# A change to a kernel

A Trainium2 kernel in raw Bass. Each change is traced through the code before it is run; then its result is given, and at the end why.

## The inputs

From the reference program:

~~~python
kernel_name = 'mk_seq_preln_d2_jaxref_r8_c606b5'
~~~

The reference program's inputs, by name, type and shape:

~~~text
L0_attn_data: float32 [4, 256, 512]
L0_attn_weight: float32 [512, 512]
L0_attn_mask: int32 [512, 512]
L0_ffn_weight_int4: int8 [512, 256]
L0_ffn_weight_scale: float16 []
L0_ffn_bias: float16 [512]
L1_attn_codes_attn: int32 [4, 512, 512]
L1_attn_scales_attn: float32 [4, 512, 8]
L1_attn_codes_gu: int32 [2, 1792, 512]
L1_attn_scales_gu: float32 [2, 1792, 8]
L1_attn_codes_down: int32 [512, 1792]
L1_attn_scales_down: float32 [512, 28]
L1_attn_lora_A_h: float32 [6, 16, 512]
L1_attn_lora_A_down: float32 [16, 1792]
L1_attn_lora_B_attn: float32 [4, 512, 16]
L1_attn_lora_B_gu: float32 [2, 1792, 16]
L1_attn_lora_B_down: float32 [512, 16]
L1_ffn_w_gate: float32 [1376, 512]
L1_ffn_w_up: float32 [1376, 512]
L1_ffn_w_down: float32 [512, 1376]
L1_ffn_mlp_output_scale: float32 [512]
L1_ffn_lr_A: float32 [512, 64]
L1_ffn_lr_B: float32 [64, 512]
L1_ffn_up_reorder_index: int32 [512]
L1_ffn_down_reorder_index: int32 [1376]
~~~

## The kernel

This version passes the check below. Parts that the changes do not touch are left out, as marked.

~~~python
from contextlib import ExitStack
import itertools
import numpy as np
import concourse.bass as bass
from concourse import mybir
F32, F32R, F16 = mybir.dt.float32, mybir.dt.float32r, mybir.dt.float16
BF16 = mybir.dt.bfloat16
I8, I32, U32 = mybir.dt.int8, mybir.dt.int32, mybir.dt.uint32
ALU = mybir.AluOpType
ACT = mybir.ActivationFunctionType
AX, AXY = mybir.AxisListType.X, mybir.AxisListType.XY
P = 128
D = 512
T = 1024
NT = T // P
KD = D // P
HT = T // 2
FI = 1792
NG = FI // 256
FF = 1376
NFT = (FF + P - 1) // P
RANK = 16
FP4_BLOCK = 16
KEPT = 128
LR = 64
EPS = 1e-5
NF4_SHIFT = 4096.0
LEAST_LARGE = 1.5 * 2.0 ** 22
# ... lines 29 to 32 left out
HITS, FALLS, RISES = 0, 1, 2
LOOK_ORDER = (HITS, FALLS, RISES)
HIT_VALUE = RISES + 2
HIT_CODES = (0, 1, 14, 15)
PE_LOWS = 3
MASK_LOWS = 2
LOW_IN_TURNS = (2, 3, 6, 7)
LATER_SUMS = {("h", 0, 1): 6, ("h", 0, 2): 7, ("h", 1, 0): 4, ("h", 1, 1): 5}
MORE_HOTS = 24
ACT_FALLS = 20
def act_falls(t):
    return t >= ACT_FALLS
def split_done(ln, n):
    return ("act", "tlow", ln, n) if ln < PE_LOWS else ("dve", "tdiff", ln, n)
def hot_ring(t):
    return "hot" if t < MORE_HOTS else "hot8"
FALLING = ((6, 252 / 256, 0), (5, 17 / 256, 0), (4, 103 / 256, -7), (3, 299 / 512, -21))
RISING = ((8, 92 / 256, 105 / 256, 0), (9, 83 / 256, 103 / 256, 0), (10, 121 / 256, 252 / 256, -19),
          (12, 291 / 256, 797 / 256, -10))
PARTS = {HITS: 1, FALLS: 2, RISES: 2}
def two_factors(value):
    ones = 1.0 + np.arange(1024.0) / 1024.0
    others = np.float16(value / ones)
    i = np.argmin(np.abs(others.astype(np.float64) * ones - value))
    return ones[i], others[i]
def nf4_tables():
    codes = np.arange(16.0)
# ... lines 60 to 93 left out
def constants():
    ident = np.eye(P, dtype=np.float32)
    groups = np.kron(np.eye(4, dtype=np.float32), np.ones((32, 32), np.float32))
    channel = np.arange(D, dtype=np.float32).reshape(KD, P).T.copy()
    levels, diag = nf4_tables()
    return {"c_ident": ident, "c_groups": groups, "c_channel": channel, "c_levels": levels, "c_diag": diag}
CU = 2
INT4_RATE = 0.6
EARLY_RATE = 0.7
ATT_RATE = 0.5
NF4_RATE = 0.43
MAX_RATE = 1.0
FP4_RATE = 0.8
CHUNKS = [(f, min(512, FF - f)) for f in range(0, FF, 512)]
PER = FF * D // P
GM_PARTS = [(c, min(2 * D, PER - c)) for c in range(0, PER, 2 * D)]
GM_ALL = [(name, i) for name in ("gate", "up", "down") for i in range(len(GM_PARTS))]
HN = NT // 2
AHEAD = tuple((NG - 1, n) for n in range(HN, HN + 3))
SCALED_AT = {(0, 0): (0, 1), (0, 2): (1, HN), (HN - 1, 0): (HN, NT)}
NB_X = (D - KEPT) // FP4_BLOCK
NB_H = FF // FP4_BLOCK
OUTER = {"gate": [4, 4, 3], "up": [4, 4, 3], "down": [KD] * 3}
STREAM = [(name, c) for name in ("gate", "up", "down") for c in range(len(CHUNKS))]
def row_tiles(c):
    f0, w = CHUNKS[c]
    return [(t, min(P, w - t * P)) for t in range((w + P - 1) // P)]
class Plan:
    def __init__(self):
        self.steps, self.nth, self.kinds = [], {}, {}
        self.rings, self.slot, self.freed = {}, {}, {}
        self.dma_sum, self.dma_at = {}, {}
    def note(self, kind, *key):
        self.kinds[kind] = self.kinds.get(kind, 0) + 1
        self.nth[(kind, *key)] = self.kinds[kind]
    def add(self, kind, *key):
        self.note(kind, *key)
        self.steps.append((kind, *key))
    def take(self, ring, size, key, *freed_by):
        users = self.rings.setdefault(ring, [])
        n = len(users)
        self.slot[(ring, key)] = n % size
        self.freed[(ring, key)] = users[n - size] if n >= size else ()
        users.append(freed_by)
    def inherit(self, ring, slots):
        self.rings[ring] = [next((u for i, u in reversed(list(enumerate(self.rings.get(old, [])))) if i % size == slot),
                                 ()) for old, size, slot in slots]
    def sends(self, name, key, n=1):
        self.dma_sum[name] = self.dma_sum.get(name, 0) + 16 * n
        self.dma_at[key] = (name, self.dma_sum[name])
class Side:
    def __init__(self, gen, rate=1.0):
        self.gen, self.rate, self.owed = gen, rate, 0.0
    def step(self):
        self.owed += self.rate
        while self.owed >= 1.0:
            self.owed -= 1.0
            next(self.gen, None)
def weave(main, *sides):
    for _ in main:
        for side in sides:
            side.step()
def drain(gen):
    for _ in gen:
        pass
def nf4_jobs():
    jobs, last_of = [], {}
    for k0 in range(0, KD, CU):
        for p in range(3):
            jobs.append(dict(of=("attn", p), k0=k0, lora="qkv", last=p == 2, fresh=p == 0, after=None))
    for k0 in range(0, KD, CU):
        jobs.append(dict(of=("attn", 3), k0=k0, lora="out", last=True, fresh=True, after=None))
    n_attn = len(jobs)
    def add_gate_up(g):
        for k0 in range(0, KD, CU):
            jobs.append(dict(of=("gu", g), k0=k0, lora=("gu", g), last=True, fresh=True,
                             after=("gu", g - 2, 1) if g >= 2 else ("block", 1 + g)))
        last_of["gu", g] = len(jobs) - 1
    def add_down(g):
        jobs.append(dict(of=("down", g), k0=2 * (g % 2), lora=("down", g), last=True, fresh=True,
                         after=("d", g - 2, 1) if g >= 2 else ("merged",)))
        last_of["down", g] = len(jobs) - 1
# ... lines 176 to 181 left out
def lora_items(jobs):
    sides = {}
    for side in ("left", "right"):
        items, users, in_turn = [], {}, itertools.cycle((("slot", 0), ("slot", 1)))
        for i, j in enumerate(jobs):
# ... lines 187 to 192 left out
            if all(name != it["name"] for it in items):
                place = (kind, j["k0"] // CU if side == "left" else 0) if stays else next(in_turn)
                free = i - 2 if stays else max(users.get(place, 0), i - 2)
                items.append(dict(name=name, side=side, place=place, first=i, split=max(
# ... lines 197 to 204 left out
def make_plan():
    p = Plan()
    jobs, n_attn, last_of = nf4_jobs()
    p.jobs, p.n_attn, p.last_of = jobs, n_attn, last_of
    through, made, unsettled, halved = {None}, [0], [], []
    p.turns = 0
    def turn_bank(key, *freed_by):
        p.take("turn", 2, key, *freed_by)
        p.turns += 1
    def fetch(i):
        p.add("fetch", i)
        p.sends("raw_in", ("raw", i))
    def cast(i):
        p.add("cast", i)
    def ship(i):
        p.add("ship", i)
        p.sends("codes_out", ("codes", i))
    def spread(t):
        if t < CU * len(jobs):
            p.add("spread", t)
            p.sends(f"rep_in{t % 2}", ("rep", t))
    def scales(t):
        if t < CU * len(jobs):
            p.add("scales", t)
            p.sends(f"sc_in{t % 3}", ("sc", t), 1 if jobs[t // CU]["lora"] == "qkv" else 2)
    sides, rests = lora_items(jobs), []
    p.sides = sides
    def lora_load(side, n):
        if n < len(sides[side]):
            p.add("lora_load", side, n)
            p.sends(f"lora_{side}", ("lora", side, n), 2 if sides[side][n]["name"][0] == "qkv" else 3)
    def stacks(i):
        for side, items in sides.items():
            for n, it in enumerate(items):
                if it["split"] == i:
                    p.add("stack", side, n)
                    rests.append((side, n))
    def stack_rests():
        while rests:
            side, n = rests.pop(0)
            p.add("rest", side, n)
            lora_load(side, n + 1)
    def hits(t):
        if t == MORE_HOTS:
            assert ("merge_mm", KD - 1) in p.nth
            p.inherit("hot8", [("hot", 6, i) for i in range(6)])
            p.rings["hot8"] += [(("pe", "merge_mm", KD - 1),)] * 2
        for m in LOOK_ORDER:
            p.add("ramp" if m == RISES or m == FALLS and act_falls(t) else "hit", t, m)
            p.take(hot_ring(t), 6 if t < MORE_HOTS else 8, (t, m), ("pe", "spent", t, m))
    def look(t):
        p.add("look", t)
        for m in LOOK_ORDER:
            p.note("spent", t, m)
    def lora(t):
        if jobs[t // 2]["last"]:
            p.add("lora", t)
            p.note("made", t)
    def assemble(t):
        j = jobs[t // 2]
        p.add("assemble", t)
        p.note("scaled", t)
        if not j["fresh"]:
            p.note("merged", t)
            if not j["last"]:
                p.take("q_out", 2, ("z", t), ("dve", "merged", t))
        if j["last"]:
            unsettled.append(t)
    def high_parts():
        while unsettled:
            p.add("high_part", unsettled[0])
            halved.append(unsettled.pop(0))
    def low_parts():
        while halved:
            p.add("low_part", halved.pop(0))
    def nf4_weights():
        cast(0)
        ship(0)
        fetch(1)
        spread(0)
        p.add("load_rest")
        spread(1)
        for t in range(3):
            scales(t)
        lora_load("left", 0)
        lora_load("right", 0)
        yield
        cast(1)
        ship(1)
        fetch(2)
        stacks(0)
        hits(0)
        yield
        tiles = 2 * len(jobs)
        for t in range(tiles + 1):
            i, u = t // CU, t % CU
            high_parts()
            if u == 0 and i + 2 < len(jobs):
                cast(i + 2)
                if i + 3 < len(jobs):
                    fetch(i + 3)
            if u == 1 and i + 2 < len(jobs):
                ship(i + 2)
            spread(t + 2)
            stack_rests()
            if t < tiles:
                look(t)
            if t:
                assemble(t - 1)
                lora(t - 1)
            low_parts()
            if t + 1 < tiles:
                hits(t + 1)
            if t:
                scales(t + 2)
            if t and u == 0:
                if i > 1:
                    stacks(i - 1)
                made[0] = i
            yield
    nf4 = nf4_weights()
    def until(i, *sides):
        while made[0] <= i:
            assert jobs[made[0]]["after"] in through
            next(nf4)
            if made[0] > i:
                break
            for side in sides:
                side.step()
        if any(t // CU <= i for t in unsettled):
            high_parts()
            low_parts()
    def ready_batches():
        while True:
            if made[0] < len(jobs) and jobs[made[0]]["after"] in through:
                next(nf4, None)
            yield
    ready_nf4 = ready_batches()
    def maxima():
        p.add("idx")
        p.sends("idx_in", "idx", 3)
        def load(n):
            if n < len(GM_ALL):
                p.add("gm_load", *GM_ALL[n])
                p.sends(f"wide_in{n % 2}", ("gm", *GM_ALL[n]))
        load(0)
        load(1)
# ... lines 352 to 359 left out
    def fp4_weights():
        def gather(n):
            if n < len(STREAM):
                name, c = STREAM[n]
                p.add("gather", name, c)
                p.sends(f"gather_in{n % 2}", ("gather", name, c), len(row_tiles(c)) if name == "down" else KD)
        def finish(key):
            p.add("wfinish", *key)
            p.sends(f"q_out{p.slot['q_out', ('w', *key)]}", ("wstored", *key))
        gather(0)
        gather(1)
# ... lines 371 to 374 left out
            def turn(o):
                p.add("wturn", name, c, o)
                turn_bank(("w", name, c, o), ("dve", "wread", name, c, o))
# ... lines 378 to 397 left out
    def stats(ln, n):
        p.add("stats", ln, n)
        if n % HN == HN - 1:
            p.add("var", ln, n // HN)
    def known(ln, half):
        if ("known", ln, half) not in p.nth:
            p.add("known", ln, half)
            p.note("sqrt", ln, half)
    def norm(ln, n):
        known(ln, n // HN)
        p.add("norm", ln, n)
        p.take("ztok", 2, ("norm", ln, n), ("pe", "turn", ln, n))
# ... lines 410 to 434 left out
    def product(blk, n):
        p.add("product", blk, n)
        if blk == 2:
            p.note("biased", n)
        p.take("main", 3, ("product", blk, n), ("dve", "add", blk, n))
        if n == NT - 1:
            through.add(("block", blk))
    def add(blk, n):
        p.add("add", blk, n)
        stats(blk, n)
# ... lines 445 to 451 left out
                    product(*turned)
                if multiplied and multiplied[0]:
                    add(*multiplied)
                added = multiplied if multiplied and multiplied[0] else None
                multiplied, turned = turned, (blk, n)
                if ln == 0 and n < HN // 2:
                    stats(0, HN + 2 * n)
                    stats(0, HN + 2 * n + 1)
                    if n == 1:
                        added = (0, NT - 1)
                yield
    def int4_weights():
        yield
        p.add("int4_wide")
        for low in range(2):
            for t in range(2):
                p.add("int4_mul", low, t)
                yield
    fetch(0)
    p.add("load_x")
    for n in range(NT):
        p.sends(f"x_in{n}", ("x", n))
    p.add("const")
    p.sends("const_in", "const", 3)
    p.add("minus")
    p.add("mask_load")
    for k in range(KD):
        p.sends(f"mask_in{k}", ("mask", k))
    p.sends("groups_in", "groups")
    for k in range(KD):
        p.sends(f"weight_in{k}", ("weight", k))
    next(ready_nf4)
    p.add("int4_load")
    p.sends("int4_in", "int4", 3)
    for n in range(HN):
        stats(0, n)
    p.add("mask_sum")
    known(0, 0)
    p.rings["hot"] = [(), (), (), (("dve", "mask_mul", KD - 1),), (("dve", "mask_sum"),), (("dve", "mask_sum"),)]
    p.add("mask_keep")
    turn_bank("mask", ("dve", "mask_keep"))
    side_max = Side(greatest, MAX_RATE)
    weave(stages(), Side(itertools.chain(int4_weights(), greatest), INT4_RATE), Side(ready_nf4, EARLY_RATE))
    until(n_attn - 1, side_max)
# ... lines 496 to 548 left out
    def turn_early(n):
        p.add("turn", 3, n)
        turn_bank(("ln", 3, n), split_done(3, n))
    def split_early(n):
        p.add("tsplit", 3, n)
        p.add("tdiff", 3, n)
# ... lines 555 to 583 left out
    rows = [[(name, t) for name in ("gate", "up") for t in range(f0 // P, (f0 + w + P - 1) // P)] for f0, w in CHUNKS]
    p.rows = rows
    def fetch_pair(c):
        ring, size = ("row", 3) if c == 0 else ("late", 8)
        def gather_row(i):
            p.add("rowfetch", c, i)
            p.take(ring, size, ("row", c, i), ("pe", "rowturn", c, i))
            p.sends(f"{ring}_in{p.slot[ring, ('row', c, i)]}", ("row", c, i))
        for i in range(min(size, len(rows[c]))):
            gather_row(i)
# ... lines 594 to 604 left out
    def turn4(key, *freed_by):
        p.take("turn4", 4, key, *freed_by)
    def main4(key, *freed_by):
        p.take("main4", 4, key, *freed_by)
    first_fetch = fetch_pair(0)
    for what, g, half in order:
        until(last_of["gu" if what == "gu" else "down", g])
        if (what, g, half) == ("d", NG - 1, 0):
            drain(fp4)
            p.add("perm")
            p.sends("perm_in", "perm", 2)
            p.sends("lr_in", "lr", 2)
            next(first_fetch)
        for i, _ in enumerate((gate_up if what == "gu" else down)(g, half)):
# ... lines 619 to 628 left out
    def norm4_rest():
        yield from range(HN)
        yield None
        yield from norm_turn(3, HN)
        yield None
        yield None
    def permuted():
        turned = multiplied = None
        for n in norm4_rest():
            if turned is not None:
                p.add("pprod", turned)
                main4(("p", turned), ("dve", "ptake", turned))
            if multiplied is not None:
                p.add("ptake", multiplied)
                if multiplied == HN + 1:
                    p.add("rec", "x", 0, 0)
            multiplied, turned = turned, n
            yield
# ... lines 647 to 661 left out
    def turn_bank(key, *freed_by):
        p.turn_in4.add(key)
        turn4(key, *freed_by)
# ... lines 665 to 673 left out
    def low_a(half):
        p.add("low_a", half)
        main4(("la", half), ("dve", "low_take", half))
    def low_b(*tiles):
        for n in tiles:
            p.add("low_b", n)
            (turn4 if n in LOW_IN_TURNS else main4)(("lb", n), ("act", "low_sum", n))
# ... lines 681 to 685 left out
        def multiply(item):
            if item and item[0] == "h":
                p.add("hprod", *item)
                if item[2] == 0:
                    main4(("d", item[1]), ("dve", "fin", item[1]))
# ... lines 691 to 749 left out
    def down_rows(c):
        for ch in range(KD):
            key = ("down", c, ch)
            p.add("drow", c, ch)
            p.take("down", 4, key, ("pe", "drow", c, ch))
            p.sends(f"down_in{p.slot['down', key]}", key)
            turn4(key, ("dve", "drow", c, ch))
            yield
# ... lines 758 to 782 left out
    for n in range(NT):
        p.sends("out_stored", ("out", n))
    return p
class Queue:
    def __init__(self, eng):
        self.eng, self.met = eng, {}
    def wait_ge(self, sem, value):
        if self.met.get(sem, 0) < value:
            self.eng.wait_ge(sem, value)
            self.met[sem] = value
class Steady:
    def __init__(self, queue, sem):
        self.queue, self.sem, self.n = queue, sem, 0
    def up(self, ins):
        ins.then_inc(self.sem, 1)
        self.n += 1
    def wait_ge(self):
        self.queue.wait_ge(self.sem, self.n)
def program(nc, a, out):
    with ExitStack() as ctx:
        build(nc, a, out, ctx)
def build(nc, a, out, ctx):
    plan = make_plan()
    jobs, n_attn, last_of = plan.jobs, plan.n_attn, plan.last_of
    V, S, G, PE, SP = nc.vector, nc.scalar, nc.gpsimd, nc.tensor, nc.sync
    sems = {}
    def sem(name):
        if name not in sems:
            sems[name] = ctx.enter_context(nc.semaphore(name))
        return sems[name]
    def done(engine, kind, *key):
        return sem(f"{kind}_{engine}"), plan.nth[(kind, *key)]
    def landed(key):
        name, value = plan.dma_at[key]
        return sem(name), value
    def dma_sem(key):
        return sem(plan.dma_at[key][0])
    def vacant(ring, key):
        return [landed(m[1]) if m[0] == "dma" else done(*m) for m in plan.freed[(ring, key)]]
    def sb(name, shape, dt, where=ctx):
        return where.enter_context(nc.sbuf_tensor(name, shape, dt))
    banks = [ctx.enter_context(nc.psum_tensor(f"bank{i}", [P, 512], F32)) for i in range(8)]
# ... lines 825 to 834 left out
    q_tmp = [(sb(f"q_a{i}", [P, 512], F32), sb(f"q_m{i}", [P, 512], F32), sb(f"q_c{i}", [P, 32], F32),
              sb(f"q_r{i}", [P, 32], F32)) for i in range(2)]
    q_out = [sb(f"q_d{i}", [P, 512], F32) for i in range(2)]
    up_idx, down_idx = sb("up_idx", [P, KD], I32), sb("down_idx", [P, NFT], I32)
    mscale = sb("mscale", [P, KD], F32)
    gm = sb("gm", [P, len(GM_ALL) + 9], F32)
    x_d, out_d = a["x"].rearrange("(n p) d -> p n d", p=P), out.rearrange("(n p) d -> p n d", p=P)
    scr = {"gate": nc.dram_tensor("gate_dq", [FF, D], F32).ap(), "up": nc.dram_tensor("up_dq", [FF, D], F32).ap(),
           "down": nc.dram_tensor("down_dq", [D, FF], F32).ap()}
    rooms = [nc.dram_tensor(f"codes{i}", [CU, P, 512], F16).ap() for i in range(4)]
    with ExitStack() as early:
        wide_buf = sb("wide_buf", [P, 4 * D], F32, early)
        raw = sb("raw", [P, CU, 512], I32, early)
        c16 = sb("c16", [P, CU, 512], F16, early)
        reps = [sb(f"rep{i}", [P, 4, 512], F16, early) for i in range(2)]
        hots = [sb(f"hot{i}", [P, 4, 512], F16, early) for i in range(6)]
        scales = [sb(f"sc{i}", [P, 512], F32, early) for i in range(3)]
        wsum = [sb(f"wsum{i}", [P, 512], F32, early) for i in range(2)]
        at_h, at_l = sb("at_h", [P, KD, HT], F32R, early), sb("at_l", [P, KD, HT], F32R, early)
        lora_raw = {"left": sb("lora_left", [P, CU * P], F32, early), "right": sb("lora_right", [P, 512], F32, early)}
        lora_slot = {"left": [sb(f"left_slot{i}", [P, CU * P], F32R, early) for i in range(2)],
                     "right": [sb(f"right_slot{i}", [P, 512], F32R, early) for i in range(2)]}
        left_gu = [sb(f"left_gu{i}", [P, CU * P], F32R, early) for i in range(2)]
        right_down = sb("right_down", [P, 512], F32R, early)
        with ExitStack() as first:
            w_out = sb("wo_h", [P, KD, 512], F32R, first), sb("wo_l", [P, KD, 512], F32R, first)
        with ExitStack() as then:
            wide_bufs = wide_buf, sb("wide2", [P, 4 * D], F32, then)
            hots += [sb(f"hot{i}", [P, 4, 512], F16, then) for i in (6, 7)]
    with ExitStack() as late:
        xq_h, xq_l = sb("xq_h", [P, KD, T], F32R, late), sb("xq_l", [P, KD, T], F32R, late)
        hid = sb("hid", [P, NT, FF], F32, late)
        blk = sb("blk", [P, NT, FF // FP4_BLOCK], F32, late)
        gm4 = sb("gm4", [P, 12], F32, late)
        rec = sb("rec", [P, NT, FF // FP4_BLOCK], F32, late)
        row = sb("row", [1, P], F32, late)
        channel = sb("channel", [P, KD], F32, late)
        w_more = sb("w3_h", [P, KD, 512], F32R, late), sb("w3_l", [P, KD, 512], F32R, late)
        w_last = sb("w4_h", [P, 1, 512], F32R, late), sb("w4_l", [P, 1, 512], F32R, late)
    with ExitStack() as end:
        low_sum = sb("low_sum", [P, NT, D], F32, end)
    wraw = wide_buf[:].rearrange("p (k n) -> p k n", k=KD)
    wmask = [hots[4 + k // 2][:].rearrange("p q n -> p (q n)").bitcast(I32)[:, k % 2 * D:(k % 2 + 1) * D]
             for k in range(KD)]
    qkv_rest = w_out[1][0:64, KD - 1, :]
# ... lines 880 to 884 left out
    scale16 = q_tmp[0][0][:, D // 2:D // 2 + 1].bitcast(F16)[:, 0:1]
    packed = q_tmp[0][1][:, 0:D // 2].bitcast(I32)
    w16 = q_tmp[1][1][:, 0:D // 2].bitcast(F16)
    int4_wide = wide_buf[:, 0:2 * D].bitcast(I32)
    nib = wide_buf[:, 2 * D:4 * D].bitcast(I32)
    hs = [(at_h[:, 2 * i:2 * i + 2, :], at_l[:, 2 * i:2 * i + 2, :]) for i in range(2)]
    zp = hid[:].rearrange("p n f -> p (n f)")[:, NT * (FF - D):].rearrange("p (n d) -> p n d", n=NT)
    pf, pi = hid[:, 0, D:2 * D], hid[:, 1, D:2 * D].bitcast(I32)
    perm = [xq_l[:, k, HT:T] for k in range(KD)]
    lrw = hid[:, 2, D:D + KD * LR + D]
# ... lines 895 to 907 left out
    def main(key):
        return banks[plan.slot["main", key]]
    def turn(key):
        if ("turn", key) in plan.slot:
            return banks[3 + plan.slot["turn", key]]
        return banks[(3 + plan.turn4, 5, 6, 4 - plan.turn4)[plan.slot["turn4", key]]]
    def main4(key):
        return banks[(0, 1, 2, 7)[plan.slot["main4", key]]]
    def low_bank(n):
        return turn(("lb", n)) if n in LOW_IN_TURNS else main4(("lb", n))
    def turn_vacant(key):
        return vacant("turn" if ("turn", key) in plan.slot else "turn4", key)
    def tok(n):
        return slice(n * P, (n + 1) * P)
    def half_of(half):
        return slice(half * HT, (half + 1) * HT)
    def weight_of(j):
        what, g = j["of"]
        if what == "attn":
            return w_out if g == 3 else wring[2]
        return wring[g % 2] if what == "gu" else wring[2]
    def weight_vacant(j):
        what, g = j["of"]
        if what == "gu":
            return done("pe", "product", 1 + g, NT - 1) if g < 2 else done("pe", "gu_mm", g - 2, 1, 1, 1)
        if what == "down":
            return done("pe", "dn_mm", g - 2, NT - 1) if g >= 2 else done("pe", "merge_mm", KD - 1)
        return None
    def masked(k):
        return done("pool", "mask_low", k) if k < MASK_LOWS else done("dve", "mask_rest", k)
    def x_settled(ln, n):
        if ln == 0:
            return landed(("x", n))
        return done("dve", "dn_add", NG - 1, n) if ln == 3 else done("dve", "add", ln, n)
    def plain(j):
        return j["lora"] == "qkv"
    def o_bank(half, o):
        return main(("o", half, o)) if o != 3 * (1 - half) else turn(("o", half, o))
    def codes_of(j):
        what, g = j["of"]
        k0 = j["k0"]
        if what == "attn":
            return a["codes_attn_t"][g][k0 * P:(k0 + CU) * P, :]
        if what == "gu":
            return a["codes_gu_t"][g][k0 * P:(k0 + CU) * P, :]
        return a["codes_down_t"][256 * g:256 * g + 256, :]
    def scales_of(t):
        j, u = jobs[t // CU], t % CU
        what, g = j["of"]
        k = j["k0"] + u
        if plain(j):
            return a["scales_qkv"][g][k * P:(k + 1) * P, :]
        if what == "down":
            return a["scales_down_t"][4 * g + 2 * u:4 * g + 2 * u + 2, :]
        return (a["scales_out_t"] if what == "attn" else a["scales_gu_t"][g])[2 * k:2 * k + 2, :]
    def look_bank(t):
        return banks[5 + t % 3]
    def codes_in_place(t):
        return reps[t % 2][:]
    def lora_rows(it):
        return (64, 2 * 64) if it["name"][0] == "qkv" else (32, 3 * 32)
    def lora_source(it):
        kind, side = it["name"][0], it["side"]
        if kind == "qkv":
            return a["lora_b_qkv"][:, it["name"][1] * P:(it["name"][1] + CU) * P] if side == "left" else a["lora_a_qkv"]
        if kind == "out":
            return a["lora_a_out"][:, it["name"][1] * P:(it["name"][1] + CU) * P] if side == "left" else a["lora_b_out"]
        if kind == "gu":
            return a["lora_a_gu"][:, it["name"][1] * P:(it["name"][1] + CU) * P]
        if kind == "down":
            return a["lora_b_down"]
        what, g = kind
        return a["lora_b_gu"][g] if what == "gu" else a["lora_a_down"][:, 256 * g:256 * g + 256]
    def lora_at(it):
        if it["place"][0] == "slot":
            return lora_slot[it["side"]][it["place"][1]]
        return left_gu[it["place"][1]] if it["side"] == "left" else right_down
    def lora_part(it):
        if it["name"][0] == "qkv":
            return slice(64, 128)
        return slice(32, 64) if it["side"] == "left" else slice(64, 96)
    def pass3(psum, lh, ll, rh, rl, first, last, **kw):
        PE.matmul(psum, lh, rh, start=first, stop=False, **kw)
        PE.matmul(psum, lh, rl, start=False, stop=False, **kw)
        return PE.matmul(psum, ll, rh, start=False, stop=last, **kw)
    def weights_end(queue):
        queue.wait_ge(*done("pe", "spent", 2 * len(jobs) - 1, LOOK_ORDER[-1]))
        queue.wait_ge(*done("pe", "made", 2 * len(jobs) - 1))
        queue.wait_ge(*done("dve", "made", 2 * len(jobs) - 1))
    def phase_ends(queue):
        queue.wait_ge(*done("pe", "dn_mm", NG - 1, NT - 1))
        queue.wait_ge(*done("pe", "wturn", "down", len(CHUNKS) - 1, KD - 1))
        weights_end(queue)
        queue.wait_ge(*done("act", "cast", len(jobs) - 1))
        for name in ("gate", "up", "down"):
            for c in range(len(CHUNKS)):
                for o in range(OUTER[name][c]):
                    queue.wait_ge(*landed(("wstored", name, c, o)))
    def fp4_source(item):
        kind, n, c = item
        if kind == "x":
            return zp[:, n, :], D, D - KEPT, blk[:, n, 0:NB_X], rec[:, n, 0:NB_X]
        f0, w = CHUNKS[c]
        nq = w if c < len(CHUNKS) - 1 else w - KEPT
        b0, b1 = f0 // FP4_BLOCK, (f0 + nq) // FP4_BLOCK
        return hid[:, n, f0:f0 + w], w, nq, blk[:, n, b0:b1], rec[:, n, b0:b1]
    def split_runs(tiles):
        return [(0, sum(nr == P for _, nr in tiles), P)] + [(t, t + 1, nr) for t, nr in tiles if nr < P]
    def turned_view(bank, nr, lo, hi):
        return bank[0:nr, lo * P:hi * P].rearrange("p (k c) -> p k c", c=P)
    def quant_place(item, part, nr, lo, hi):
        kind, n, c = item
        if kind == "x":
            return (xq_h, xq_l)[part][:, lo:hi, tok(n)]
        return hq[plan.slot["hq", item]][part][0:nr, lo:hi, :]
    def item_tiles(item):
        return row_tiles(item[2]) if item[0] == "h" else [(t, P) for t in range(KD)]
    def row_buf(c, i):
        if c == 0:
            return row_bufs[plan.slot["row", ("row", c, i)]]
        return late_bufs[plan.slot["late", ("row", c, i)]]
    def wround_size(name, c, o):
        f0, fw = CHUNKS[c]
        if name == "down":
            return P, fw, fw if c < len(CHUNKS) - 1 else fw - KEPT
        return min(P, fw - o * P), D, D - KEPT
    def zt_vacant(ln, n):
        if ln in (1, 2):
            return [done("pe", "product", ln, n)]
        return [done("pe", "gu_mm", NG - 1, n // HN, 1, 1)] if ln == 3 else []
    def pair_vacant(c):
        if c == 1:
            return [done("pe", "low_a", 1)]
        return [(sem("hmm_pe"), 2 * plan.nth["hmm", 0, NT - 1])] if c == 2 else []
    def down_vacant(c):
        return [(sem("hmm_pe"), 2 * plan.nth["hmm", 1, NT - 1])] if c < 2 else [
            done("pe", "rowturn", 2, len(plan.rows[2]) - 1)]
    def down_weights(c, part, lo, hi):
        if c < 2:
            return (wring[2], w_more)[c][part][:, lo:hi, :]
        return w_last[part][:] if lo == 2 else w_split[part][:, lo:hi, :]
    def pe_program():
        pe = Queue(PE)
        for step in plan.steps:
# ... lines 1052 to 1144 left out
            elif kind == "merge_mm":
                i, = key
                bank, (vh, vl), (wh, wl) = main(("merge", i)), wring[2], w_out
                pe.wait_ge(*done("dve", "made", CU * n_attn - 1))
                for m in vacant("main", ("merge", i)):
                    pe.wait_ge(*m)
# ... lines 1151 to 1311 left out
                c, ch = key
                bank, src, w = turn(("down", c, ch)), late_bufs[plan.slot["down", ("down", c, ch)]], CHUNKS[c][1]
                pe.wait_ge(*landed(("down", c, ch)))
                for m in turn_vacant(("down", c, ch)):
                    pe.wait_ge(*m)
                for t, nr in row_tiles(c):
                    last = PE.transpose(bank[0:nr, tok(t)], src[:, t * P:t * P + nr], ident)
                last.then_inc(sem("drow_pe"), 1)
    def act_program():
        act = Queue(S)
        for step in plan.steps:
            kind, key = step[0], step[1:]
            if kind == "const":
                act.wait_ge(*landed("const"))
                act.wait_ge(*done("dve", "const"))
            elif kind == "load_x":
                for n in range(HN):
                    S.dma_start(x[:, n, :], x_d[:, n, :]).then_inc(dma_sem(("x", n)), 16)
            elif kind == "ship" and key[0] == 0:
                act.wait_ge(*done("act", "cast", 0))
                S.dma_start(rooms[0].rearrange("u p n -> p u n"), c16[:]).then_inc(dma_sem(("codes", 0)), 16)
            elif kind == "fetch":
                i, = key
                if i:
                    act.wait_ge(*done("act", "cast", i - 1))
                S.dma_start(raw[:], codes_of(jobs[i]).rearrange("(u p) o -> p u o", p=P)).then_inc(
                    dma_sem(("raw", i)), 16)
            elif kind == "cast":
                i, = key
                act.wait_ge(*landed(("raw", i)))
                if i:
                    act.wait_ge(*landed(("codes", i - 1)))
                S.copy(c16[:], raw[:]).then_inc(sem("cast_act"), 1)
            elif kind == "known":
                ln, half = key
                act.wait_ge(*done("dve", "var", ln, half))
                S.activation(stats[:, :, 0], mv[:, HN * half:HN * half + HN, 1], ACT.Sqrt).then_inc(
                    sem("sqrt_act"), 1)
            elif kind == "norm":
                ln, n = key
                act.wait_ge(*done("dve", "known", ln, n // HN))
                for m in vacant("ztok", ("norm", ln, n)):
                    act.wait_ge(*m)
                S.activation(ztok[plan.slot["ztok", ("norm", ln, n)]][:], x[:, n, :], ACT.Identity,
                             bias=mv[:, n, 0:1], scale=inv_dev[:, n:n + 1]).then_inc(sem("norm_act"), 1)
            elif kind == "tsplit":
                ln, n = key
                act.wait_ge(*done("pe", "turn", ln, n))
                for m in zt_vacant(ln, n):
# ... lines 1361 to 1370 left out
            elif kind == "stack":
# ... lines 1372 to 1374 left out
                if it["before"] is not None:
                    act.wait_ge(*done("pe", "made", CU * it["before"] + CU - 1))
                S.copy(lora_at(it)[0:rows, :], lora_raw[key[0]][0:rows, :]).then_inc(sem("stack_act"), 1)
            elif kind == "ramp":
                t, m = key
                act.wait_ge(*landed(("rep", t)))
                for v in vacant(hot_ring(t), (t, m)):
                    act.wait_ge(*v)
                bias, slope = (levels[:, FALLS:FALLS + 1], -1.0) if m == FALLS else (
                    levels[:, RISES:RISES + 1], levels[:, RISES + 1:RISES + 2])
                S.activation(hots[plan.slot[hot_ring(t), (t, m)]][:], codes_in_place(t), ACT.Relu, bias=bias,
                             scale=slope).then_inc(sem("ramp_act"), 1)
            elif kind == "high_part":
# ... lines 1388 to 1500 left out
    def dve_program():
        dve = Queue(V)
        steady = Steady(dve, sem("dve_steady"))
        def least_scale(gmax, lo):
            steady.up(V.tensor_scalar(lo, gmax, 1.0 / 2688.0, 1e-12, ALU.mult, ALU.max))
            steady.wait_ge()
            return V.tensor_scalar(lo, lo, 1e-12, None, ALU.mult)
        def reciprocals(r, c):
            steady.up(V.reciprocal(r, c))
            steady.wait_ge()
            steady.up(V.tensor_scalar(r, r, 1.0 + 2.0 ** -22, None, ALU.mult))
            steady.wait_ge()
        def blocks_of(t, nq):
            return t[:, 0:nq].rearrange("p (b c) -> p b c", c=FP4_BLOCK)
        def spread_of(t, rows, nq):
            return t.unsqueeze(2).broadcast_to([rows, nq // FP4_BLOCK, FP4_BLOCK])
        def magic(ua, um, nq):
            steady.up(V.tensor_scalar(um[:, 0:nq].bitcast(U32), ua[:, 0:nq].bitcast(U32), 0x7F800000, 0x00400000,
                                      ALU.bitwise_and, ALU.bitwise_or))
            steady.wait_ge()
            return V.tensor_scalar(um[:, 0:nq], um[:, 0:nq], 1.5, 2.0 ** 22, ALU.max, ALU.mult)
        for step in plan.steps:
# ... lines 1523 to 1535 left out
            elif kind == "mask_mul":
# ... lines 1537 to 1539 left out
                wk = wraw[:, k, :].rearrange("p (b c) -> p b c", c=32)
                V.tensor_tensor(wk, wk, keep[:, k, :].unsqueeze(2).broadcast_to([P, 16, 32]),
                                ALU.mult).then_inc(sem("mask_mul_dve"), 1)
            elif kind == "mask_rest":
# ... lines 1544 to 1625 left out
                last.then_inc(sem("rest_dve"), 1)
            elif kind == "hit":
                t, m = key
                dve.wait_ge(*landed(("rep", t)))
                for v in vacant(hot_ring(t), (t, m)):
                    dve.wait_ge(*v)
# ... lines 1632 to 1638 left out
                ins.then_inc(sem("hit_dve"), 1)
# ... lines 1640 to 1819 left out
            elif kind == "allone":
# ... lines 1821 to 1823 left out
                steady.wait_ge()
                V.tensor_copy(row[:, 1:P], row[:, 0:1].broadcast_to([1, P - 1])).then_inc(sem("allone_dve"), 1)
            elif kind == "floor":
                what, = key
# ... lines 1828 to 1890 left out
        def gather(dst, table, rows, key):
            G.indirect_dma_start(dst, None, table, bass.IndirectOffsetOnAxis(ap=rows.bitcast(U32), axis=0)).then_inc(
                dma_sem(key), 16)
        def round_off(ua, um, nq, sem_in, own):
            pool.wait_ge(*sem_in)
            G.tensor_tensor(ua[:, 0:nq], ua[:, 0:nq], um[:, 0:nq], ALU.add).then_inc(own.sem, 1)
            own.n += 1
            own.wait_ge()
            return G.tensor_tensor(ua[:, 0:nq], ua[:, 0:nq], um[:, 0:nq], ALU.subtract)
# ... lines 1900 to 1971 left out
                    for w in ("gate", "up"):
                        for wc in range(len(CHUNKS)):
                            for o in range(OUTER[w][wc]):
                                pool.wait_ge(*landed(("wstored", w, wc, o)))
                gather(row_buf(c, i)[0:nr, :], scr[name], down_idx[0:nr, t:t + 1], ("row", c, i))
    def sp_program():
        sp = Queue(SP)
        for step in plan.steps:
            kind, key = step[0], step[1:]
            if kind == "const":
                for dst, src in ((ztok[0][:, 0:P], "c_ident"), (levels[:], "c_levels"), (diag[:], "c_diag")):
                    SP.dma_start(dst, a[src]).then_inc(dma_sem("const"), 16)
            elif kind == "mask_load":
                mask_v = a["mask_t"].rearrange("(k p) n -> p k n", p=P)
                for k in range(KD):
                    SP.dma_start(wmask[k], mask_v[:, k, :]).then_inc(dma_sem(("mask", k)), 16)
                SP.dma_start(groups, a["c_groups"]).then_inc(dma_sem("groups"), 16)
                weight_v = a["weight_t"].rearrange("(k p) n -> p k n", p=P)
                for k in range(KD):
                    SP.dma_start(wraw[:, k, :], weight_v[:, k, :]).then_inc(dma_sem(("weight", k)), 16)
            elif kind == "int4_load":
                SP.dma_start(packed.rearrange("p (t o) -> p t o", t=2),
                             a["int4_t"].rearrange("(t p) o -> p t o", p=P)).then_inc(dma_sem("int4"), 16)
                SP.dma_start(scale16, a["scale"].broadcast_to([P, 1])).then_inc(dma_sem("int4"), 16)
                SP.dma_start(bias16, a["bias"].broadcast_to([P, D])).then_inc(dma_sem("int4"), 16)
            elif kind == "load_rest":
                for n in range(HN, NT):
                    SP.dma_start(x[:, n, :], x_d[:, n, :]).then_inc(dma_sem(("x", n)), 16)
            elif kind == "ship" and key[0]:
                i, = key
                sp.wait_ge(*done("act", "cast", i))
                if i >= 4:
                    sp.wait_ge(*landed(("rep", CU * (i - 4) + CU - 1)))
                SP.dma_start(rooms[i % 4].rearrange("u p n -> p u n"), c16[:]).then_inc(dma_sem(("codes", i)), 16)
            elif kind == "spread":
                t, = key
                sp.wait_ge(*landed(("codes", t // CU)))
                if t >= 2:
                    sp.wait_ge(*done("dve", "hit", t - 2, HITS if act_falls(t - 2) else FALLS))
                    sp.wait_ge(*done("act", "ramp", t - 2, RISES))
                src = rooms[t // CU % 4][t % CU].rearrange("(r j) n -> r (j n)", j=4)
                SP.dma_start(reps[t % 2][:], src.unsqueeze(1).broadcast_to([32, 4, 4 * 512])).then_inc(
                    dma_sem(("rep", t)), 16)
            elif kind == "scales":
                t, = key
                if t >= 3:
                    sp.wait_ge(*done("dve", "scaled", t - 3))
                if plain(jobs[t // CU]):
                    SP.dma_start(scales[t % 3][:, 0:8], scales_of(t)).then_inc(dma_sem(("sc", t)), 16)
                else:
                    for b in range(2):
                        SP.dma_start(scales[t % 3][64 * b:64 * b + 64, :],
                                     scales_of(t)[b:b + 1, :].broadcast_to([64, 512])).then_inc(dma_sem(("sc", t)), 16)
            elif kind == "lora_load":
                side, n = key
                it = plan.sides[side][n]
# ... lines 2028 to 2030 left out
                for r0 in range(0, stacked, rows):
                    SP.dma_start(lora_raw[side][r0:r0 + rows, :], lora_source(it)).then_inc(dma_sem(("lora", *key)), 16)
            elif kind == "idx":
                SP.dma_start(up_idx[:], a["up_idx_tiles"]).then_inc(dma_sem("idx"), 16)
                SP.dma_start(down_idx[:], a["down_idx_tiles"]).then_inc(dma_sem("idx"), 16)
                SP.dma_start(mscale[:], a["mlp_scale"]).then_inc(dma_sem("idx"), 16)
            elif kind == "gm_load":
                name, i = key
# ... lines 2039 to 2041 left out
                else:
                    sp.wait_ge(*done("dve", "gm_max", *GM_ALL[n - 2]))
                SP.dma_start(wide_buf[:, n % 2 * 2 * D:n % 2 * 2 * D + w], a[name + "_flat"][:, c0:c0 + w]).then_inc(
                    dma_sem(("gm", *key)), 16)
            elif kind == "wfinish":
# ... lines 2047 to 2053 left out
                sp.wait_ge(*done("dve", "wfinish", *key))
                SP.dma_start(dst, q_out[plan.slot["q_out", ("w", *key)]][0:orow, 0:w]).then_inc(
                    dma_sem(("wstored", *key)), 16)
            elif kind == "phase":
                phase_ends(sp)
            elif kind == "perm":
                weights_end(sp)
                SP.dma_start(channel[:], a["c_channel"]).then_inc(dma_sem("perm"), 16)
                SP.dma_start(pi, a["up_idx"].rearrange("(o d) -> o d", o=1).broadcast_to([P, D])).then_inc(
                    dma_sem("perm"), 16)
                SP.dma_start(lrw[:, 0:KD * LR].rearrange("p (k r) -> p k r", r=LR),
                             a["lr_a"].rearrange("(k p) r -> p k r", p=P)).then_inc(dma_sem("lr"), 16)
                SP.dma_start(lrw[0:LR, KD * LR:], a["lr_b"]).then_inc(dma_sem("lr"), 16)
            elif kind == "drow":
                c, ch = key
                f0, w = CHUNKS[c]
                for m in vacant("down", ("down", c, ch)):
                    sp.wait_ge(*m)
                SP.dma_start(late_bufs[plan.slot["down", ("down", c, ch)]][:, 0:w],
                             scr["down"][ch * P:(ch + 1) * P, f0:f0 + w]).then_inc(dma_sem(("down", c, ch)), 16)
            elif kind == "fin":
                n, = key
                sp.wait_ge(*done("dve", "fin", n))
                SP.dma_start(out_d[:, n, :], x[:, n, :]).then_inc(dma_sem(("out", n)), 16)
        sp.wait_ge(*landed(("out", NT - 1)))
    pe_program()
# ... lines 2080 to 2083 left out
def kernel(**inputs):
    import concourse.bacc as _bacc
    from concourse.bass_utils import run_bass_kernel_spmd as _run
    g = {k: np.asarray(v) for k, v in inputs.items()}
    t = np.ascontiguousarray
    def beside(both):
        by_group = both.reshape(2, FI // 256, 256, both.shape[2])
        return by_group.transpose(1, 3, 0, 2).reshape(FI // 256, both.shape[2], 512)
    lora_a = g["L1_attn_lora_A_h"].reshape(6 * RANK, D)
    lora_b = g["L1_attn_lora_B_attn"].transpose(0, 2, 1).reshape(4 * RANK, D)
    def rows_of(v, n):
        full = np.zeros((n, v.shape[1]), v.dtype)
        full[0:v.shape[0]] = v
        return full
    def beside_ranks(f0):
        full = np.zeros((2 * RANK, 512), np.float32)
        for i in range(2):
            full[RANK * i:RANK * i + RANK, 256 * i:256 * i + 256] = g["L1_attn_lora_B_gu"][i].T[:, f0:f0 + 256]
        return full
    def index_tiles(v):
        full = np.zeros(-(-len(v) // P) * P, v.dtype)
        full[0:len(v)] = v
        return full.reshape(-1, P).T
    def rows_by_turns(codes):
        return codes.reshape(*codes.shape[:-2], -1, 4, 32, codes.shape[-1]).swapaxes(-3, -2).reshape(codes.shape)
    arrays = {
        "x": g["L0_attn_data"].reshape(T, D),
# ... lines 2111 to 2136 left out
    aps = {k: nc.dram_tensor("in_" + k, v.shape, mybir.dt.from_np(v.dtype), kind="ExternalInput").ap()
           for k, v in arrays.items()}
    out = nc.dram_tensor("out", [T, D], F32, kind="ExternalOutput").ap()
# ... lines 2140 to 2143 left out
~~~

## The check

Each version is built for the chip and then run in the instruction-level simulator with its race detector on. The run must end, and the outputs must be finite and agree with the reference within bounds. A version can fail by a data race, a semaphore race, a deadlock, NaN or inf, wrong values, a read of memory that it has not written, or a refusal by the build. The simulator fills memory that was never written with NaN and refuses most reads of bytes that still belong to an earlier tile.

## Change 1, to the kernel above

~~~diff
--- before.py
+++ after.py
@@ -278,12 +278,7 @@
         while halved:
             p.add("low_part", halved.pop(0))
     def nf4_weights():
-        cast(0)
-        ship(0)
-        fetch(1)
-        spread(0)
         p.add("load_rest")
-        spread(1)
         for t in range(3):
             scales(t)
         lora_load("left", 0)
@@ -467,13 +462,15 @@
             for t in range(2):
                 p.add("int4_mul", low, t)
                 yield
-    fetch(0)
+    fetch(1)
     p.add("load_x")
     for n in range(NT):
         p.sends(f"x_in{n}", ("x", n))
     p.add("const")
     p.sends("const_in", "const", 3)
     p.add("minus")
+    for t in range(CU):
+        p.sends(f"rep_in{t}", ("rep", t))
     p.add("mask_load")
     for k in range(KD):
         p.sends(f"mask_in{k}", ("mask", k))
@@ -856,6 +853,8 @@
                      "right": [sb(f"right_slot{i}", [P, 512], F32R, early) for i in range(2)]}
         left_gu = [sb(f"left_gu{i}", [P, CU * P], F32R, early) for i in range(2)]
         right_down = sb("right_down", [P, 512], F32R, early)
+        with ExitStack() as begin:
+            first_codes = [sb(f"first_codes{i}", [P, 4, 512], I32, begin) for i in range(CU)]
         with ExitStack() as first:
             w_out = sb("wo_h", [P, KD, 512], F32R, first), sb("wo_l", [P, KD, 512], F32R, first)
         with ExitStack() as then:
@@ -963,7 +962,10 @@
     def look_bank(t):
         return banks[5 + t % 3]
     def codes_in_place(t):
-        return reps[t % 2][:]
+        return reps[t % 2][:] if t >= CU else first_codes[t][:]
+    def raw_codes(t):
+        rows = codes_of(jobs[0])[t * P:(t + 1) * P, :].rearrange("(r j) n -> r (j n)", j=4)
+        return rows.unsqueeze(1).broadcast_to([32, 4, 4 * 512])
     def lora_rows(it):
         return (64, 2 * 64) if it["name"][0] == "qkv" else (32, 3 * 32)
     def lora_source(it):
@@ -1327,19 +1329,16 @@
             elif kind == "load_x":
                 for n in range(HN):
                     S.dma_start(x[:, n, :], x_d[:, n, :]).then_inc(dma_sem(("x", n)), 16)
-            elif kind == "ship" and key[0] == 0:
-                act.wait_ge(*done("act", "cast", 0))
-                S.dma_start(rooms[0].rearrange("u p n -> p u n"), c16[:]).then_inc(dma_sem(("codes", 0)), 16)
             elif kind == "fetch":
                 i, = key
-                if i:
+                if i > 1:
                     act.wait_ge(*done("act", "cast", i - 1))
                 S.dma_start(raw[:], codes_of(jobs[i]).rearrange("(u p) o -> p u o", p=P)).then_inc(
                     dma_sem(("raw", i)), 16)
             elif kind == "cast":
                 i, = key
                 act.wait_ge(*landed(("raw", i)))
-                if i:
+                if i > 1:
                     act.wait_ge(*landed(("codes", i - 1)))
                 S.copy(c16[:], raw[:]).then_inc(sem("cast_act"), 1)
             elif kind == "known":
@@ -1987,8 +1986,12 @@
                     SP.dma_start(wmask[k], mask_v[:, k, :]).then_inc(dma_sem(("mask", k)), 16)
                 SP.dma_start(groups, a["c_groups"]).then_inc(dma_sem("groups"), 16)
                 weight_v = a["weight_t"].rearrange("(k p) n -> p k n", p=P)
+                SP.dma_start(codes_in_place(0).rearrange("p j n -> p (j n)"), raw_codes(0)).then_inc(
+                    dma_sem(("rep", 0)), 16)
                 for k in range(KD):
                     SP.dma_start(wraw[:, k, :], weight_v[:, k, :]).then_inc(dma_sem(("weight", k)), 16)
+                SP.dma_start(codes_in_place(1).rearrange("p j n -> p (j n)"), raw_codes(1)).then_inc(
+                    dma_sem(("rep", 1)), 16)
             elif kind == "int4_load":
                 SP.dma_start(packed.rearrange("p (t o) -> p t o", t=2),
                              a["int4_t"].rearrange("(t p) o -> p t o", p=P)).then_inc(dma_sem("int4"), 16)
@@ -1997,16 +2000,16 @@
             elif kind == "load_rest":
                 for n in range(HN, NT):
                     SP.dma_start(x[:, n, :], x_d[:, n, :]).then_inc(dma_sem(("x", n)), 16)
-            elif kind == "ship" and key[0]:
+            elif kind == "ship":
                 i, = key
                 sp.wait_ge(*done("act", "cast", i))
-                if i >= 4:
+                if i > 4:
                     sp.wait_ge(*landed(("rep", CU * (i - 4) + CU - 1)))
                 SP.dma_start(rooms[i % 4].rearrange("u p n -> p u n"), c16[:]).then_inc(dma_sem(("codes", i)), 16)
             elif kind == "spread":
                 t, = key
                 sp.wait_ge(*landed(("codes", t // CU)))
-                if t >= 2:
+                if t >= 2 * CU:
                     sp.wait_ge(*done("dve", "hit", t - 2, HITS if act_falls(t - 2) else FALLS))
                     sp.wait_ge(*done("act", "ramp", t - 2, RISES))
                 src = rooms[t // CU % 4][t % CU].rearrange("(r j) n -> r (j n)", j=4)
~~~

### Trace

1. Hunks in order.
 - `nf4_weights`: drops `cast(0)`, `ship(0)`, `fetch(1)`, `spread(0)`, `spread(1)` from the first stretch.
 - Plan prologue: `fetch(0)` becomes `fetch(1)`. `sends("rep_in0", ("rep", 0))` and `sends("rep_in1", ("rep", 1))` are noted by hand.
 - Buffers: `first_codes`, two I32 `[128, 4, 512]` tiles, in a nested stack `begin` closed before `first`.
 - `codes_in_place(t)` returns `first_codes[t]` for t < 2. `raw_codes(t)` is a broadcast DRAM view.
 - ACT: `ship(0)` removed; the guards in `fetch` and `cast` become `i > 1`.
 - SP `mask_load`: two DMAs into `first_codes`, incrementing `rep_in0` and `rep_in1`.
 - SP `ship`: handles every i, guard `i > 4`. SP `spread`: guard `t >= 2 * CU`, that is t >= 4.

2. Counts for fetch, cast and ship. The first cast is now job 1, with `nth` 1. `("raw", 1)` is 16 on `raw_in` and `("codes", 1)` is 16 on `codes_out`. `fetch(2)` waits for cast 1 at `cast_act >= 1`. `cast(2)` waits for `codes_out >= 16`, so c16 is not overwritten while `ship(1)` reads it. A middle trip, `cast(7)`, waits for `codes_out >= 96`, the sixth ship. Each ship waits for its own cast, which waited for the previous ship, so only one DMA at a time is in flight on `codes_out`. These close.

3. Rooms. Ship 4 writes `rooms[0]`, which ship 0 no longer fills, so no reader precedes it. Ship 5 writes `rooms[1]` and waits for `("rep", 3)`, the last spread of job 1. `i > 4` is right.

4. Is the direct load legal and of the right values? `rows_by_turns` orders rows on the host, and `raw_codes` applies the same `(r j) n -> r (j n)` and fourfold broadcast that `spread` applies to a room. The destination is 128 partitions by 2048 int32, 8 KiB a partition, with equal dtypes if the codes are int32, which `raw[:]` as an I32 DMA target indicates. ScalarE and VectorE convert integer inputs to fp32, exact below 2^24 by the Trainium skill's VectorE page, and codes are 0 to 15. The operands close.

5. Who fills `first_codes` before `hit(0)`? `mask_load` sends `rep 0`, and both `hit` and `ramp` begin with `landed(("rep", t))`, which for t = 0 is `rep_in0 >= 16`. For t = 1 it is `rep_in1 >= 16`. The names agree with the plan's `sends`.

6. Now the semaphore `rep_in0` over its first two DMAs. `rep 0` is +16 (target 16) and `rep 2` is +16 (target 32), both issued from SP. Does anything make `rep 0` land, and its waiters pass, before `spread(2)` is issued? Before the change, `spread(2)` waited for `done("dve", "hit", 0, FALLS)` and `done("act", "ramp", 0, RISES)`; both had waited for `rep 0`. With t = 2 and the guard t >= 4, both waits are gone. The remaining wait is `sp.wait_ge(*landed(("codes", 1)))`.

7. Does `codes 1` imply `rep 0` by another route? `ship(1)` waits for `cast(1)`; `cast(1)` waits for `raw 1`, from a DMA issued on ACT at the start. In plan order `cast(1)`, `ship(1)`, `fetch(2)`, `stacks(0)` come before `hits(0)`, so ACT has not reached `ramp(0)` when it does `cast(1)`. What precedes `cast(1)` on ACT is const, loads, `known(0, 0)` and early stage steps. The body of `stages` is partly left out, but in the plan no `rep` wait kind has been added by then: `hits` is the only user of that key apart from later ships.

8. What else does SP wait for before `spread(2)`? Its order is `mask_load`, `int4_load`, `load_rest`, `scales(0..2)`, `lora_load` 0 twice, `ship(1)`, `spread(2)`. Scales wait only from t = 3. The three hidden lines of `lora_load` concern the first load of each side; its predecessor would be nothing. `side.step` rates put the third nf4 stretch at the third stage step (0.7, 1.4, then 0.4 + 0.7 = 1.1), while `gm_load` follows five int4 steps at rate 0.6, so it comes later. No path from `rep 0` is found.

9. Does sharing the SP queue order the two? The Trainium skill's DMA page says two DMAs of one engine are not ordered in completion, and that when two in flight share one semaphore a wait can pass on the later one's partial increments. So `rep_in0 >= 16` of `hit(0)` and `ramp(0)` can be met by increments from both `rep 0` and `rep 2`. In the same way `spread(3)` waits only for `codes 1`, and `rep_in1 >= 16` of `hit(1)` can be met by `rep 3`. In time `rep 0` is likely long landed, but no semaphore says so.

10. From t = 4 on: `spread(4)` waits for hit 2 and ramp 2, which waited for `rep_in0 >= 32`; t = 5 likewise. The fault is confined to t = 2 and 3. `reps[0]` itself is first written at t = 2, so skipping the wait has no memory hazard.

11. Memory under `first_codes`. `begin` closes before `first`, so `w_out` (two 8 KiB tiles) takes the same 16 KiB. `qkv_rest = w_out[1][0:64, KD - 1, :]` then lies on `first_codes[1][0:64, 3, :]`. Is it written before `hit(1)` has read? `stack_rests()` at t = 0 precedes `hits(1)`, but the lines that use `qkv_rest` and the body of `rest` are left out. A data race there is a possibility that the printed lines do not decide. The main writes of `w_out` belong to jobs 6 and 7, long after the hits of t = 1.

12. Weighing. Certain from printed lines on every schedule: two DMAs on `rep_in0`, and two on `rep_in1`, unordered with the waits at 16. Second: the possible overlap of `qkv_rest` with `first_codes[1]`, a data race. Space and operands show no fault. The forecast is that the race detector stops on a semaphore race at `rep_in0`, met first by `hit(0)` or `ramp(0)` against `spread(2)`.

Verdict before the run: it fails with a semaphore race (chance of passing: 17 in 100).

### Result

The version failed with a data race.

~~~text
RaceCondition: Single-core race (core 0)
READ(first_codes1) without proper synchronization with prior op WRITE(wo_l) which is DVE instruction #51, but this READ is only synchronized with DVE instructions through #48.
Prior Instruction I-6559 : DVE TensorTensor wait:S[stack_act]>=2 out=[dt.float32r@wo_l_set+1536:[[2048, 64], [1, 512]]] in=[dt.float32@lora_right_set:[[512, 64], [1, 512]], dt.float32r@right_slot0_set:[[512, 64], [1, 512]]] op=AluOpType.subtract  update:S[rest_dve]++1
Current Instruction I-6561 : DVE TensorScalarPtr wait:S[rep_in1]>=16 out=[dt.float16@hot3_set:[[2048, 128], [1, 2048]]] in=[dt.int32@first_codes1_set:[[2048, 128], [1, 2048]], dt.float32@levels_set:[[5, 128], [1, 1]], dt.float32@levels_set+4:[[5, 128], [1, 1]]] op0=AluOpType.is_equal reverse0=False op1=AluOpType.mult reverse1=False apply_transpose=False is_tensor_scalar_addr=False is_scalar_tensor_tensor=False is_tensor_tensor_scan=False negate_second_output=False  update:S[hit_dve]++1
  Fil
~~~

## Trying a fix

Step 11 left this fault open; the message confirms it. DVE I-6559 writes `wo_l+1536` (`qkv_rest`, rows 0 to 63) before DVE I-6561 reads `first_codes1`. Waiting cannot preserve codes overwritten first, so separate memory is needed. Step 9's semaphore races on `rep_in0` and `rep_in1` are mended too.

~~~diff
--- before.py
+++ after.py
@@ -853,7 +853,7 @@
                      "right": [sb(f"right_slot{i}", [P, 512], F32R, early) for i in range(2)]}
         left_gu = [sb(f"left_gu{i}", [P, CU * P], F32R, early) for i in range(2)]
-        right_down = sb("right_down", [P, 512], F32R, early)
         with ExitStack() as begin:
             first_codes = [sb(f"first_codes{i}", [P, 4, 512], I32, begin) for i in range(CU)]
+        right_down = sb("right_down", [P, 512], F32R, early)
         with ExitStack() as first:
             w_out = sb("wo_h", [P, KD, 512], F32R, first), sb("wo_l", [P, KD, 512], F32R, first)
@@ -2010,4 +2010,6 @@
                 t, = key
                 sp.wait_ge(*landed(("codes", t // CU)))
+                if CU <= t < 2 * CU:
+                    sp.wait_ge(*landed(("rep", t - CU)))
                 if t >= 2 * CU:
                     sp.wait_ge(*done("dve", "hit", t - 2, HITS if act_falls(t - 2) else FALLS))
~~~

Starting at `right_down` moves both code tiles down 2 KiB; `first_codes1` ends 6144 bytes into `wo_l`, where `qkv_rest` begins. Peak space does not grow. `right_down` is likely first filled for the down jobs, long after the hits of t = 1; a left-out early alias of it is the main risk. Spreads 2 and 3 now follow the increments that the waits at 16 count, and the direct loads wait for nothing, so no cycle arises. Chance of passing: 80 in 100.

The patched version passed the check.

The pass confirms that starting `first_codes` at `right_down` ends the overlap; the patched version was not run on a chip. It gives up only sharing with the tail of `wo_l`. No run tested the new waits alone, so "Step 9's semaphore races on `rep_in0` and `rep_in1` are mended too" names races that no run showed; those waits likely add more order than needed. `right_down`'s first use was a guess at left-out lines. The try's "separate memory is needed" is too strict: a plan that puts the remainder's step after `hits(1)`, with waits for the hits and ramps of t = 1, could also protect the codes, if no left-out line needs the remainder earlier.

## Why change 1 failed

Tiles of two stacks of which one closes before the other opens can share bytes: that rule comes from the code's nested `ExitStack`s, the unsynchronized pair from the message. Before the change `hit(1)` read `reps[1]`, which `w_out` did not overlap.

A chip would be harmed (not run): the codes land first, and the remainder replaces a quarter of them on 64 partitions.

The trace in hindsight. Step 11 reached the exact bytes and the order, but called the pair undecided, and step 12 ranked it second. The printed code pointed further: `stacks(0)` queues the first pieces, `p.add("rest", side, n)` follows, `rest_dve` is incremented in `dve_program`, and the name `qkv_rest` suggests a piece live from the first jobs.

Steps 6 to 9 argue for a semaphore race, which step 12 put first. The failing run's message names only the data race, and the patched version adds waits there, so neither run settles whether there was one. Step 9 used one half of the Trainium skill's DMA page. The same page says that a semaphore increment lands only after every earlier write of that SDMA engine, across its queues. `rep 0`, `rep 1` and `ship(1)` are all issued from SP in that order, and their shapes likely give k = 16 each. So `codes 1` reaching 16, awaited by `spread(2)` and `spread(3)`, likely implies that both had landed, and an increment that comes after the ones a wait counts cannot make that wait pass early. Step 12's "Certain from printed lines on every schedule" was unfounded. Step 8 also misplaces `int4_load`: the plan adds it after `load_rest`, `scales(0..2)` and the two `lora_load` steps, because `next(ready_nf4)` comes first; the outcome does not turn on it.

To carry over. When a change places a new buffer in a stack that closes before other tiles are allocated, in a later stack or in the outer one, list every named view of the tiles that reuse its bytes, here `qkv_rest`, and check for each that all uses of the one are ordered before the first write of the other.
